# A change to a kernel

A Trainium2 kernel in raw Bass. Each change is traced through the code before it is run; then its result is given, and at the end why.

## The inputs

From the reference program:

~~~python
kernel_name = 'mk_gnn_preln_d1_gnn_r8_870089'
_drawn_inputs = setup_inputs
def setup_inputs(seed: int=0):
    np.random.seed(seed)
    _w = jnp.asarray
    def _rec_inputs():
        import jax
        import jax.numpy as jnp
        _gk = jax.random.key(seed)
        x = -0.000202 + 1 * jax.random.normal(jax.random.fold_in(_gk, 1), (6250, 128), jnp.float32)
        src = jax.random.randint(jax.random.fold_in(_gk, 2), (200000,), 0, 6250, jnp.int32)
        dst = jnp.minimum((6250 * jax.random.uniform(jax.random.fold_in(_gk, 3), (200000,)) ** 2.0).astype(jnp.int32), 49999)
        _o = jnp.argsort(dst, stable=True)
        src = src[_o]
        dst = dst[_o]
        edge_type_30 = jax.random.randint(jax.random.fold_in(_gk, 12), (200000,), 0, 30, jnp.int32)
        return (x, src, dst, edge_type_30)
    x, src, dst, edge_type_30 = _rec_inputs()
    def _L0_gnn_setup():
        import jax, jax.numpy as jnp
        import numpy as np
        N_NODES = 6250
        N_EDGES = 75000
        D_IN = 128
        D_OUT = 128
        NUM_REL = 10
        key = jax.random.key(seed)
        k_x, k_ei, k_et, k_w, k_b = jax.random.split(key, 5)
        x = jax.random.normal(k_x, (N_NODES, D_IN), dtype=jnp.float32)
        edge_index = jax.random.randint(k_ei, (2, N_EDGES), 0, N_NODES, dtype=jnp.int64)
        edge_types = jax.random.randint(k_et, (N_EDGES,), 0, 3 * NUM_REL, dtype=jnp.int64)
        bound = 1.0 / np.sqrt(D_IN)
        W = jax.random.uniform(k_w, (3, D_IN, D_OUT), minval=-bound, maxval=bound, dtype=jnp.float32)
        b = jax.random.uniform(k_b, (3, D_OUT), minval=-bound, maxval=bound, dtype=jnp.float32)
        return {'x': x, 'edge_index': edge_index, 'edge_types': edge_types, 'W': W, 'b': b}
    _L0_gnn_all = _L0_gnn_setup()
    _L0_gnn_in = {k: v for k, v in _L0_gnn_all.items() if k in ('W', 'b')}
    del _L0_gnn_all
    return {'x': x, 'src': src, 'dst': dst, 'edge_type_30': edge_type_30, 'L0_gnn_W': _L0_gnn_in['W'], 'L0_gnn_b': _L0_gnn_in['b']}
def setup_inputs(seed=0):
    import zlib
    import numpy as np
    out = dict(_drawn_inputs(seed))
    spreads = {}
    factors = {'L0_gnn_b': 3.052}
    for name, (base, spread) in spreads.items():
        noise = np.random.default_rng([zlib.crc32(name.encode()), seed]).standard_normal(out[name].shape)
        drawn = base * np.exp(spread * noise) if base else spread * noise
        out[name] = jnp.asarray(drawn.astype(out[name].dtype))
    for name, factor in factors.items():
        out[name] = (out[name] * factor).astype(out[name].dtype)
    return out
~~~

## The kernel

This version passes the check below. Lines that stand in the diff are not repeated here, as marked.

~~~python
from contextlib import ExitStack
import concourse.bass as bass
from concourse import mybir
F32 = mybir.dt.float32
BF16 = mybir.dt.bfloat16
I32 = mybir.dt.int32
ALU = mybir.AluOpType
ACT = mybir.ActivationFunctionType
# ... lines 9 to 15 stand in the diff
def kernel_body(
    nc: bass.Bass,
    x: bass.AP,
    src: bass.AP,
    dst: bass.AP,
    edge_type: bass.AP,
    W: bass.AP,
    b: bass.AP,
    out: bass.AP,
):
    N, D = x.shape
    E = src.shape[0]
    R = W.shape[0]
    RD = R * D
    BLOCKS = -(-N // P)
    NPAD = BLOCKS * P
    LAST_ROWS = N - (BLOCKS - 1) * P
    TILES = -(-E // P)
    LAST_EDGES = E - (TILES - 1) * P
    GROUPS = TILES // GROUP
    TAIL = TILES - GROUPS * GROUP
    assert GROUPS % RING == 0 and 0 < TAIL < GROUP and D == P
    SLABS = -(-TILES // P)
# ... lines 39 to 44 stand in the diff
    assert BLOCKS % XCH == 0
    CH = BLOCKS // XCH
    table = nc.dram_tensor("node_table", (R * NPAD, D), F32, kind="Internal").ap()
    with ExitStack() as ctx:
        def sb(name, shape, dt):
            return ctx.enter_context(nc.sbuf_tensor(name, shape, dt))
        def ps(name, shape, dt=F32):
            return ctx.enter_context(nc.psum_tensor(name, shape, dt))
# ... lines 53 to 64 stand in the diff
        b3 = sb("b3", [3, RD], F32)
        b_rest = sb("b_rest", [3, RD], F32)
        b_part = sb("b_part", [3, 3, RD], BF16)
        b_sum = sb("b_sum", [3, RD], F32)
        b_split = sb("b_split", [3, RD], BF16)
        ones3 = sb("ones3", [3, P], BF16)
        ident = sb("ident", [P, P], F32)
# ... lines 72 to 80 stand in the diff
        dst_col = sb("dst_col", [P, SLABS * P], F32)
        tile_min = sb("tile_min", [P, SLABS], F32)
        tile_max = sb("tile_max", [P, SLABS], F32)
        NG = GROUPS + 1
        edge_ends = sb("edge_ends", [1, 2, NG], F32)
# ... lines 86 to 115 stand in the diff
        centred = sem("centred")
        turned = sem("turned")
        relu_made = sem("relu_made")
        projected = sem("projected")
        y_copied = sem("y_copied")
        y_stored = [sem(f"y_stored{i}") for i in range(YBUF)]
# ... lines 122 to 127 stand in the diff
        sums_zeroed = sem("sums_zeroed")
        gathered = [sem(f"gathered{i}") for i in range(RING)]
        tail_gathered = sem("tail_gathered")
# ... lines 131 to 141 stand in the diff
        x_blocks = x[0:(BLOCKS - 1) * P, :].rearrange("(w p) f -> p w f", p=P)
# ... lines 143 to 167 stand in the diff
                    y_stored[w % YBUF], 16)
            for c in range(CH):
                sp.wait_ge(result_made, c + 1)
                w0, w1 = c * XCH, (c + 1) * XCH
                if c < CH - 1:
                    sp.dma_start(out_blocks[:, w0:w1, :], x_sb[:, w0:w1, :]).then_inc(result_stored, 16)
                else:
                    sp.dma_start(out_blocks[:, w0:w1 - 1, :], x_sb[:, w0:w1 - 1, :]).then_inc(result_stored, 16)
                    sp.dma_start(out[N - LAST_ROWS:N, :], x_sb[0:LAST_ROWS, w1 - 1, :]).then_inc(result_stored, 16)
            sp.wait_ge(result_stored, 16 * (CH + 1))
        @block.gpsimd
        def _(pool):
            pool.memset(x_sb[:, BLOCKS - 1, :], 0.0).then_inc(pads_set, 1)
            for rows in (src_rows, dst_rows, type_rows):
                pool.memset(rows[:, FULL_SLABS, :], 0).then_inc(pads_set, 1)
            pool.memset(ident[:, :], 0.0).then_inc(ident_made, 1)
# ... lines 184 to 200 stand in the diff
            pool.memset(sums[:, :, :], 0.0).then_inc(sums_zeroed, 1)
            def gather(slot, j, rows, landed):
                pool.indirect_dma_start(
                    msg[0:rows, slot, j, 0:D], None, table,
# ... lines 205 to 210 stand in the diff
                    pool.wait_ge(slots_free, r * RING + s + 1)
                    pool.sem_inc(groups_begun, 1)
                    for j in range(GROUP):
                        gather(s, j, P, gathered[s])
            pool.wait_ge(slots_free, GROUPS + 1)
            pool.wait_ge(idx_copied, GROUPS + 1)
            for j in range(TAIL):
                gather(0, j, P if j < TAIL - 1 else LAST_EDGES, tail_gathered)
        @block.scalar
        def _(act):
# ... lines 221 to 239 stand in the diff
                        act.wait_ge(projected, w - 1)
                    act.activation(hT[:, w % 2, :], ps_t[w % 2][:, :], ACT.Relu).then_inc(relu_made, 1)
                if w >= 1:
                    v = w - 1
                    act.wait_ge(projected, v + 1)
# ... lines 245 to 321 stand in the diff
            sum_windows(GROUPS, 0, tail_gathered, 16 * TAIL, TAIL, LAST_EDGES)
        @block.vector
        def _(dve):
            dve.memset(ones3[:, :], 1.0).then_inc(b_steps, 1)
            dve.wait_ge(consts_landed, 64)
            dve.wait_ge(ident_made, 2)
            dve.tensor_copy(b_part[:, 0, :], b3[:, :]).then_inc(b_steps, 1)
            dve.wait_ge(b_steps, 2)
            dve.tensor_tensor(b_rest[:, :], b3[:, :], b_part[:, 0, :], ALU.subtract).then_inc(b_steps, 1)
            dve.wait_ge(b_steps, 3)
            dve.tensor_copy(b_part[:, 1, :], b_rest[:, :]).then_inc(b_steps, 1)
            dve.wait_ge(b_steps, 4)
            dve.tensor_tensor(b_part[:, 2, :], b_rest[:, :], b_part[:, 1, :], ALU.subtract).then_inc(b_steps, 1)
            dve.wait_ge(b_steps, 5)
            dve.tensor_scalar(b_sum[:, :], b_part[:, 0, :], ident[0:3, 0:1], None, ALU.mult).then_inc(b_steps, 1)
            for i in (1, 2):
                dve.wait_ge(b_steps, 5 + i)
                dve.scalar_tensor_tensor(out=b_sum[:, :], in0=b_part[:, i, :], scalar=ident[0:3, i:i + 1],
# ... lines 340 to 437 stand in the diff
    import numpy as _np
    import concourse.bacc as _bacc
    from concourse import mybir as _mybir
    from concourse.bass_utils import run_bass_kernel_spmd as _run
    nc = _bacc.Bacc("TRN2", target_bir_lowering=False, num_devices=1)
    arrays, args = {}, []
    for name in _INS:
        a = _np.ascontiguousarray(inputs[name])
        arrays[f"in_{name}_dram"] = a
        args.append(nc.dram_tensor(f"in_{name}_dram", a.shape, _mybir.dt.from_np(a.dtype), kind="ExternalInput").ap())
    for i, (shape, dtype) in enumerate(_OUTS):
        dt = _mybir.dt.from_np(_np.dtype(dtype))
        args.append(nc.dram_tensor(f"out_{i}_dram", shape, dt, kind="ExternalOutput").ap())
    kernel_body(nc, *args)
    r = _run(nc, [arrays], core_ids=[0])
    got = tuple(r.results[0][f"out_{i}_dram"] for i in range(len(_OUTS)))
    return got[0]
~~~

## The check

Each version is built for the chip and then run in the instruction-level simulator with its race detector on. The run must end, and the outputs must be finite and agree with the reference within bounds. A version can fail by a data race, a semaphore race, a deadlock, NaN or inf, wrong values, a read of memory that it has not written, or a refusal by the build. The simulator fills memory that was never written with NaN and refuses most reads of bytes that still belong to an earlier tile.

## Change 1, to the kernel above

~~~diff
--- before.py
+++ after.py
@@ -9,7 +9,7 @@
 AX_X = mybir.AxisListType.X
 P = 128
 GROUP = 8
-RING = 5
+RING = 3
 REL_EDGE = 10
 EPS = 1e-5
 YBUF = 4
@@ -39,6 +39,9 @@
     FULL_SLABS = TILES // P
     REST_TILES = TILES - FULL_SLABS * P - 1
     DA = D + 1
+    NBUF = 8
+    ROWS_AT, DST_AT = 2, 5
+    DVE_SHARE = 2
     TPP = 4
     XCH = 7
     SLABS_E = -(-SLABS // TPP)
@@ -53,12 +56,12 @@
         def sem(name):
             return ctx.enter_context(nc.semaphore(name))
         x_sb = sb("x_sb", [P, BLOCKS, D], F32)
-        stats = sb("stats", [P, XCH, 6], F32)
+        stats = sb("stats", [P, BLOCKS, 6], F32)
         mv = sb("mv", [P, BLOCKS, 2], F32)
         var_eps = sb("var_eps", [P, BLOCKS], F32)
         std = sb("std", [P, BLOCKS], F32)
         rstd = sb("rstd", [P, BLOCKS], F32)
-        normed = sb("normed", [P, 4, D], F32)
+        normed = sb("normed", [P, NBUF, D], F32)
         hT = sb("hT", [P, 2, P], F32)
         y_sb = sb("y_sb", [P, YBUF, RD], F32)
         w_sb = sb("w_sb", [P, R, D], F32)
@@ -72,9 +75,8 @@
         src_rows = sb("src_rows", [P, SLABS, P], I32)
         dst_rows = sb("dst_rows", [P, SLABS, P], I32)
         type_rows = sb("type_rows", [P, SLABS, P], I32)
-        row_rows = sb("row_rows", [P, SLABS, P], I32)
-        rowf_rows = sb("rowf_rows", [P, SLABS, P], F32)
-        shift_rows = sb("shift_rows", [P, SLABS, P], I32)
+        rel_rows = sb("rel_rows", [P, SLABS, P], F32)
+        row_rows = sb("row_rows", [P, SLABS, P], F32)
         dstf_rows = sb("dstf_rows", [P, SLABS, P], F32)
         row_idx = sb("row_idx", [P, SLABS * P], I32)
         idx_ring = sb("idx_ring", [P, RING, GROUP], I32)
@@ -86,30 +88,36 @@
         ends_int = sb("ends_int", [1, 2, NG], I32)
         win_ends = sb("win_ends", [1, 2, NG], I32)
         win_count = sb("win_count", [1, NG], F32)
-        win_upto = sb("win_upto", [1, NG], F32)
+        extras = sb("extras", [1, NG], F32)
+        extras_upto = sb("extras_upto", [1, NG], F32)
         zeros1 = sb("zeros1", [1, NG], F32)
         plan = sb("plan", [1, NG, 3], I32)
         iota = sb("iota", [P, NPAD], F32)
-        onehot = sb("onehot", [P, GROUP, P], F32)
+        onehot = sb("onehot", [P, RING, GROUP, P], F32)
+        onehot_x = sb("onehot_x", [P, GROUP, P], F32)
         msg = sb("msg", [P, RING, GROUP, DA], F32)
         sums = sb("sums", [P, BLOCKS, DA], F32)
         deg = sb("deg", [P, BLOCKS], F32)
         rdeg = sb("rdeg", [P, BLOCKS], F32)
-        mean = sb("mean", [P, XCH, D], F32)
         ps_t = [ps(f"ps_t{i}", [P, P]) for i in range(2)]
         ps_y = [ps(f"ps_y{i}", [P, RD]) for i in range(2)]
         ps_e = [ps(f"ps_e{i}", [P, TPP * P]) for i in range(2)]
-        ps_sum = ps("ps_sum", [P, DA])
+        ps_first = [bank[:, 0:DA] for bank in (ps_y[0], ps_y[1], ps_e[0])]
+        ps_x = ps("ps_x", [P, DA])
         x_landed = [sem(f"x_landed{c}") for c in range(CH)]
         pads_set = sem("pads_set")
-        edges_landed = sem("edges_landed")
+        rows_landed = sem("rows_landed")
+        dst_landed = sem("dst_landed")
         consts_landed = sem("consts_landed")
         ident_made = sem("ident_made")
         iota_made = sem("iota_made")
         rows_made = sem("rows_made")
+        rows_turned = sem("rows_turned")
+        rows_copied = sem("rows_copied")
         b_steps = sem("b_steps")
         ends_made = sem("ends_made")
         stats_made = sem("stats_made")
+        mv_made = sem("mv_made")
         var_made = sem("var_made")
         std_made = sem("std_made")
         rstd_made = sem("rstd_made")
@@ -122,6 +130,7 @@
         edges_turned = sem("edges_turned")
         edges_copied = sem("edges_copied")
         ends_turned = sem("ends_turned")
+        ends_reduced = sem("ends_reduced")
         plan_steps = sem("plan_steps")
         plan_made = sem("plan_made")
         ones_set = sem("ones_set")
@@ -131,11 +140,14 @@
         groups_begun = sem("groups_begun")
         idx_copied = sem("idx_copied")
         slots_free = sem("slots_free")
+        sums_added = sem("sums_added")
         onehot_made = sem("onehot_made")
-        window_summed = sem("window_summed")
-        window_added = sem("window_added")
+        first_summed = sem("first_summed")
+        extra_made = sem("extra_made")
+        extra_summed = sem("extra_summed")
         rdeg_made = sem("rdeg_made")
         mean_made = sem("mean_made")
+        mean_scaled = sem("mean_scaled")
         result_made = sem("result_made")
         result_stored = sem("result_stored")
         block = ctx.enter_context(nc.Block())
@@ -143,25 +155,33 @@
         out_blocks = out[0:(BLOCKS - 1) * P, :].rearrange("(w p) f -> p w f", p=P)
         table_rows = table.rearrange("(g w p) f -> w p g f", g=R, p=P)
         PADS = 4
-        def edge_loads(eng, sb_rows, dram, twice):
+        def edge_loads(eng, sb_rows, dram, twice, landed):
             eng.dma_start(sb_rows[:, 0:FULL_SLABS, :],
-                          dram[0:FULL_SLABS * P * P].rearrange("(s p e) -> p s e", p=P, e=P)).then_inc(edges_landed, 16)
+                          dram[0:FULL_SLABS * P * P].rearrange("(s p e) -> p s e", p=P, e=P)).then_inc(landed, 16)
             rest = FULL_SLABS * P * P
             eng.dma_start(sb_rows[0:REST_TILES, FULL_SLABS, :],
-                          dram[rest:rest + REST_TILES * P].rearrange("(p e) -> p e", e=P)).then_inc(edges_landed, 16)
+                          dram[rest:rest + REST_TILES * P].rearrange("(p e) -> p e", e=P)).then_inc(landed, 16)
             last = dram[E - LAST_EDGES:E].rearrange("(a e) -> a e", a=1)
-            eng.dma_start(sb_rows[REST_TILES:REST_TILES + 1, FULL_SLABS, 0:LAST_EDGES], last).then_inc(edges_landed, 16)
+            eng.dma_start(sb_rows[REST_TILES:REST_TILES + 1, FULL_SLABS, 0:LAST_EDGES], last).then_inc(landed, 16)
             if twice:
                 eng.dma_start(sb_rows[REST_TILES:REST_TILES + 1, FULL_SLABS, LAST_EDGES:2 * LAST_EDGES],
-                              last).then_inc(edges_landed, 16)
+                              last).then_inc(landed, 16)
         assert 2 * LAST_EDGES == P
-        EDGE_DMAS = 10
         @block.sync
         def _(sp):
             sp.wait_ge(pads_set, PADS)
-            edge_loads(sp, dst_rows, dst, True)
-            edge_loads(sp, src_rows, src, False)
-            edge_loads(sp, type_rows, edge_type, False)
+            for c in range(CH):
+                w0, w1 = c * XCH, (c + 1) * XCH
+                if c < CH - 1:
+                    sp.dma_start(x_sb[:, w0:w1, :], x_blocks[:, w0:w1, :]).then_inc(x_landed[c], 16)
+                else:
+                    sp.dma_start(x_sb[:, w0:w1 - 1, :], x_blocks[:, w0:w1 - 1, :]).then_inc(x_landed[c], 16)
+                    sp.dma_start(x_sb[0:LAST_ROWS, w1 - 1, :], x[N - LAST_ROWS:N, :]).then_inc(x_landed[c], 16)
+                if c == 1:
+                    edge_loads(sp, type_rows, edge_type, False, rows_landed)
+                    edge_loads(sp, src_rows, src, False, rows_landed)
+                if c == 3:
+                    edge_loads(sp, dst_rows, dst, True, dst_landed)
             for w in range(BLOCKS):
                 sp.wait_ge(y_copied, w + 1)
                 sp.dma_start(table_rows[w], y_sb[:, w % YBUF, :].rearrange("p (g f) -> p g f", g=R)).then_inc(
@@ -184,17 +204,6 @@
             pool.wait_ge(ident_made, 1)
             pool.affine_select(out=ident[:, :], in_=ident[:, :], compare_op=ALU.not_equal, fill=1.0,
                                base=0, pattern=[[-1, P]], channel_multiplier=1).then_inc(ident_made, 1)
-            pool.wait_ge(edges_landed, 16 * EDGE_DMAS)
-            pool.tensor_scalar(row_rows[:, :, :], type_rows[:, :, :], float(REL_EDGE), float(NPAD),
-                               ALU.is_ge, ALU.mult).then_inc(rows_made, 1)
-            pool.tensor_scalar(shift_rows[:, :, :], type_rows[:, :, :], float(2 * REL_EDGE), float(NPAD),
-                               ALU.is_ge, ALU.mult).then_inc(rows_made, 1)
-            pool.wait_ge(rows_made, 2)
-            pool.tensor_tensor(row_rows[:, :, :], row_rows[:, :, :], shift_rows[:, :, :], ALU.add).then_inc(rows_made, 1)
-            pool.wait_ge(rows_made, 3)
-            pool.tensor_tensor(row_rows[:, :, :], row_rows[:, :, :], src_rows[:, :, :], ALU.add).then_inc(rows_made, 1)
-            pool.wait_ge(rows_made, 4)
-            pool.tensor_copy(rowf_rows[:, :, :], row_rows[:, :, :]).then_inc(rows_made, 1)
             pool.iota(iota[:, :], [[1, NPAD]], base=0, channel_multiplier=0,
                       allow_small_or_imprecise_dtypes=True).then_inc(iota_made, 1)
             pool.memset(msg[:, :, :, D:DA], 1.0).then_inc(ones_set, 1)
@@ -205,6 +214,7 @@
                     bass.IndirectOffsetOnAxis(ap=idx_ring[0:rows, slot, j:j + 1], axis=0)).then_inc(landed, 16)
             for i in range(YBUF):
                 pool.wait_ge(y_stored[i], 16 * len(range(i, BLOCKS, YBUF)))
+            pool.sem_inc(slots_free, RING)
             with pool.Fori(0, GROUPS // RING) as r:
                 for s in range(RING):
                     pool.wait_ge(idx_copied, r * RING + s + 1)
@@ -221,19 +231,12 @@
             act.dma_start(w_sb[:, :, :], W.rearrange("g k f -> k g f")).then_inc(consts_landed, 16)
             for i in range(3):
                 act.dma_start(b3[i:i + 1, :], b.rearrange("(a g) f -> a (g f)", a=1)).then_inc(consts_landed, 16)
-            act.wait_ge(pads_set, 1)
-            for c in range(CH):
-                w0, w1 = c * XCH, (c + 1) * XCH
-                if c < CH - 1:
-                    act.dma_start(x_sb[:, w0:w1, :], x_blocks[:, w0:w1, :]).then_inc(x_landed[c], 16)
-                else:
-                    act.dma_start(x_sb[:, w0:w1 - 1, :], x_blocks[:, w0:w1 - 1, :]).then_inc(x_landed[c], 16)
-                    act.dma_start(x_sb[0:LAST_ROWS, w1 - 1, :], x[N - LAST_ROWS:N, :]).then_inc(x_landed[c], 16)
             for w in range(BLOCKS + 1):
                 if w < BLOCKS and w % XCH == 0:
-                    c = w // XCH
-                    act.wait_ge(var_made, c + 1)
-                    act.activation(std[:, w:w + XCH], var_eps[:, w:w + XCH], ACT.Sqrt).then_inc(std_made, 1)
+                    for c in ([0, 1] if w == 0 else [w // XCH + 1] if w // XCH + 1 < CH else []):
+                        act.wait_ge(var_made, c + 1)
+                        act.activation(std[:, c * XCH:(c + 1) * XCH], var_eps[:, c * XCH:(c + 1) * XCH],
+                                       ACT.Sqrt).then_inc(std_made, 1)
                 if w < BLOCKS:
                     act.wait_ge(turned, w + 1)
                     if w >= 2:
@@ -245,77 +248,86 @@
                     if v >= YBUF:
                         act.wait_ge(y_stored[v % YBUF], 16 * (v // YBUF))
                     act.activation(y_sb[:, v % YBUF, :], ps_y[v % 2][:, :], ACT.Copy).then_inc(y_copied, 1)
-            act.wait_ge(edges_copied, 2 * SLABS_E)
+            act.wait_ge(rows_copied, SLABS_E)
             with act.Fori(0, GROUPS // RING) as r:
                 for s in range(RING):
-                    act.wait_ge(gathered[s], r * (16 * GROUP))
+                    act.wait_ge(slots_free, r * RING + s + 1)
                     act.activation(idx_ring[:, s, :], row_idx[:, bass.ds((r * RING + s) * GROUP, GROUP)],
                                    ACT.Copy).then_inc(idx_copied, 1)
-            act.wait_ge(gathered[0], GROUPS // RING * (16 * GROUP))
+            act.wait_ge(slots_free, GROUPS + 1)
             act.activation(idx_ring[:, 0, 0:TAIL], row_idx[:, GROUPS * GROUP:TILES], ACT.Copy).then_inc(idx_copied, 1)
             act.wait_ge(rdeg_made, 2)
-            for w in range(BLOCKS):
-                if w >= XCH:
-                    act.wait_ge(result_made, w // XCH)
-                act.activation(mean[:, w % XCH, :], sums[:, w, 0:D], ACT.Relu,
-                               scale=rdeg[:, w:w + 1]).then_inc(mean_made, 1)
+            for c in range(CH):
+                for w in range(c * XCH + DVE_SHARE, (c + 1) * XCH):
+                    last = act.activation(sums[:, w, 0:D], sums[:, w, 0:D], ACT.Relu, scale=rdeg[:, w:w + 1])
+                last.then_inc(mean_made, 1)
         @block.tensor
         def _(pe):
             pe.wait_ge(ident_made, 2)
-            def turn_edges(k, rows):
-                if k >= 2:
-                    pe.wait_ge(edges_copied, k - 1)
-                k0 = (k % SLABS_E) * TPP
-                n = min(TPP, SLABS - k0)
-                for i in range(n):
-                    last = pe.transpose(ps_e[k % 2][:, i * P:(i + 1) * P], rows[:, k0 + i, :], ident[:, :])
-                last.then_inc(edges_turned, 1)
-            pe.wait_ge(ends_made, 1)
-            for k in range(SLABS_E):
-                turn_edges(k, dstf_rows)
-            pe.wait_ge(rows_made, 5)
-            for k in range(SLABS_E, 2 * SLABS_E):
-                turn_edges(k, rowf_rows)
-            pe.wait_ge(ends_made, 3)
-            n = 2 * SLABS_E
-            for m, ends in enumerate((tile_min, tile_max)):
+            def turn(rows, turned_sem, copied_sem):
                 for k in range(SLABS_E):
-                    pe.wait_ge(edges_copied, n - 1)
-                    k0 = k * TPP
-                    for i in range(min(TPP, SLABS - k0)):
-                        last = pe.matmul(ps_e[n % 2][0:1, i * P:(i + 1) * P], ends[:, k0 + i:k0 + i + 1],
-                                         ident[:, :], start=True, stop=True)
-                    last.then_inc(edges_turned, 1)
-                    n += 1
+                    if k >= 2:
+                        pe.wait_ge(copied_sem, k - 1)
+                    for i in range(min(TPP, SLABS - k * TPP)):
+                        last = pe.transpose(ps_e[k % 2][:, i * P:(i + 1) * P], rows[:, k * TPP + i, :], ident[:, :])
+                    last.then_inc(turned_sem, 1)
+            def turn_ends():
+                for m, ends in enumerate((tile_min, tile_max)):
+                    for k in range(SLABS_E):
+                        n = m * SLABS_E + k
+                        if n < 2:
+                            pe.wait_ge(edges_copied, SLABS_E)
+                        else:
+                            pe.wait_ge(ends_reduced, n - 1)
+                        for i in range(min(TPP, SLABS - k * TPP)):
+                            last = pe.matmul(ps_e[n % 2][0:1, i * P:(i + 1) * P],
+                                             ends[:, k * TPP + i:k * TPP + i + 1], ident[:, :], start=True, stop=True)
+                        last.then_inc(ends_turned, 1)
             pe.wait_ge(consts_landed, 64)
-            pe.wait_ge(b_steps, 9)
             for w in range(BLOCKS + 1):
                 if w < BLOCKS:
                     pe.wait_ge(centred, w + 1)
                     if w >= 2:
                         pe.wait_ge(relu_made, w - 1)
-                    pe.transpose(ps_t[w % 2][:, :], normed[:, w % 4, :], ident[:, :]).then_inc(turned, 1)
+                    pe.transpose(ps_t[w % 2][:, :], normed[:, w % NBUF, :], ident[:, :]).then_inc(turned, 1)
                 if w >= 1:
                     v = w - 1
+                    if v == 0:
+                        pe.wait_ge(b_steps, 9)
                     if v >= 2:
                         pe.wait_ge(y_copied, v - 1)
                     pe.matmul(ps_y[v % 2][:, :], ones3[:, :], b_split[:, :], start=True, stop=False)
                     pe.wait_ge(relu_made, v + 1)
                     pe.matmul(ps_y[v % 2][:, :], hT[:, v % 2, :], w_sb[:, :, :].rearrange("k g f -> k (g f)"),
                               start=False, stop=True).then_inc(projected, 1)
+                if w == ROWS_AT * XCH:
+                    pe.wait_ge(rows_made, 3)
+                    turn(row_rows, rows_turned, rows_copied)
+                if w == DST_AT * XCH:
+                    pe.wait_ge(rows_copied, SLABS_E)
+                    pe.wait_ge(ends_made, 1)
+                    turn(dstf_rows, edges_turned, edges_copied)
+            pe.wait_ge(ends_made, 3)
+            turn_ends()
+            def sum_tiles(to, onehots, slot, tiles, last_rows):
+                for j in range(tiles):
+                    rows = P if j < tiles - 1 else last_rows
+                    last = pe.matmul(to, onehots[0:rows, j, :], msg[0:rows, slot, j, :],
+                                     start=(j == 0), stop=(j == tiles - 1))
+                return last
             def sum_windows(g, slot, landed, level, tiles, last_rows):
+                pe.wait_ge(onehot_made, g + 1)
+                pe.wait_ge(landed, level)
+                sum_tiles(ps_first[slot], onehot[:, slot, :, :], slot, tiles, last_rows).then_inc(first_summed, 1)
                 count = pe.value_load(plan[0:1, bass.ds(g, 1), 1:2], min_val=1, max_val=BLOCKS)
-                before = pe.value_load(plan[0:1, bass.ds(g, 1), 2:3], min_val=0, max_val=NG * BLOCKS)
-                with pe.Fori(0, count) as i:
-                    pe.wait_ge(onehot_made, before + i + 1)
-                    pe.wait_ge(landed, level)
-                    for j in range(tiles):
-                        rows = P if j < tiles - 1 else last_rows
-                        last = pe.matmul(ps_sum[:, :], onehot[0:rows, j, :], msg[0:rows, slot, j, :],
-                                         start=(j == 0), stop=(j == tiles - 1))
-                    last.then_inc(window_summed, 1)
+                with pe.If(count > 1):
+                    before = pe.value_load(plan[0:1, bass.ds(g, 1), 2:3], min_val=0, max_val=NG * BLOCKS)
+                    with pe.Fori(1, count) as i:
+                        pe.wait_ge(extra_made, before + i)
+                        sum_tiles(ps_x[:, :], onehot_x, slot, tiles, last_rows).then_inc(extra_summed, 1)
             pe.wait_ge(plan_made, 1)
             pe.wait_ge(ones_set, 1)
+            pe.wait_ge(y_copied, BLOCKS)
             with pe.Fori(0, GROUPS // RING) as r:
                 for s in range(RING):
                     sum_windows(r * RING + s, s, gathered[s], (r + 1) * (16 * GROUP), GROUP, P)
@@ -340,98 +352,135 @@
                                          in1=b_sum[:, :], op0=ALU.mult, op1=ALU.add).then_inc(b_steps, 1)
             dve.wait_ge(b_steps, 8)
             dve.tensor_copy(b_split[:, :], b_sum[:, :]).then_inc(b_steps, 1)
-            dve.wait_ge(edges_landed, 16 * EDGE_DMAS)
-            dve.tensor_copy(dstf_rows[:, :, :], dst_rows[:, :, :]).then_inc(ends_made, 1)
-            dve.wait_ge(ends_made, 1)
-            dve.tensor_reduce(tile_min[:, :], dstf_rows[:, :, :], AX_X, ALU.min).then_inc(ends_made, 1)
-            dve.tensor_reduce(tile_max[:, :], dstf_rows[:, :, :], AX_X, ALU.max).then_inc(ends_made, 1)
-            for k in range(2 * SLABS_E):
-                to = dst_col if k < SLABS_E else row_idx
-                k0 = (k % SLABS_E) * TPP * P
-                n = min(TPP * P, SLABS * P - k0)
-                dve.wait_ge(edges_turned, k + 1)
-                dve.tensor_copy(to[:, k0:k0 + n], ps_e[k % 2][:, 0:n]).then_inc(edges_copied, 1)
-            k = 2 * SLABS_E
+            def norm_stats(c):
+                w0, w1 = c * XCH, (c + 1) * XCH
+                dve.wait_ge(x_landed[c], 16 if c < CH - 1 else 32)
+                for w in range(w0, w1):
+                    dve.bn_stats(stats[:, w, :], x_sb[:, w, :]).then_inc(stats_made, 1)
+                dve.wait_ge(stats_made, w1)
+                for w in range(w0, w1):
+                    dve.bn_aggr(mv[:, w, :], stats[:, w, :]).then_inc(mv_made, 1)
+                dve.wait_ge(mv_made, w1)
+                dve.tensor_scalar(var_eps[:, w0:w1], mv[:, w0:w1, 1], EPS, None, ALU.add).then_inc(var_made, 1)
+            def norm(c):
+                w0, w1 = c * XCH, (c + 1) * XCH
+                dve.wait_ge(std_made, c + 1)
+                dve.reciprocal(rstd[:, w0:w1], std[:, w0:w1]).then_inc(rstd_made, 1)
+                dve.wait_ge(rstd_made, c + 1)
+                for w in range(w0, w1):
+                    if w >= NBUF:
+                        dve.wait_ge(turned, w - NBUF + 1)
+                    dve.tensor_scalar(normed[:, w % NBUF, :], x_sb[:, w, :], mv[:, w, 0:1], rstd[:, w:w + 1],
+                                      ALU.subtract, ALU.mult).then_inc(centred, 1)
+            def edge_rows():
+                dve.wait_ge(rows_landed, 16 * 6)
+                dve.tensor_scalar(rel_rows[:, :, :], type_rows[:, :, :], float(2 * REL_EDGE), None,
+                                  ALU.is_ge).then_inc(rows_made, 1)
+                dve.wait_ge(rows_made, 1)
+                dve.scalar_tensor_tensor(out=rel_rows[:, :, :], in0=type_rows[:, :, :], scalar=float(REL_EDGE),
+                                         in1=rel_rows[:, :, :], op0=ALU.is_ge, op1=ALU.add).then_inc(rows_made, 1)
+                dve.wait_ge(rows_made, 2)
+                dve.scalar_tensor_tensor(out=row_rows[:, :, :], in0=rel_rows[:, :, :], scalar=float(NPAD),
+                                         in1=src_rows[:, :, :], op0=ALU.mult, op1=ALU.add).then_inc(rows_made, 1)
+            def copy_turned(to, turned_sem, copied_sem):
+                for k in range(SLABS_E):
+                    k0 = k * TPP * P
+                    n = min(TPP * P, SLABS * P - k0)
+                    dve.wait_ge(turned_sem, k + 1)
+                    dve.tensor_copy(to[:, k0:k0 + n], ps_e[k % 2][:, 0:n]).then_inc(copied_sem, 1)
+            def tile_ends():
+                dve.wait_ge(dst_landed, 16 * 4)
+                dve.tensor_copy(dstf_rows[:, :, :], dst_rows[:, :, :]).then_inc(ends_made, 1)
+                dve.wait_ge(ends_made, 1)
+                dve.tensor_reduce(tile_min[:, :], dstf_rows[:, :, :], AX_X, ALU.min).then_inc(ends_made, 1)
+                dve.tensor_reduce(tile_max[:, :], dstf_rows[:, :, :], AX_X, ALU.max).then_inc(ends_made, 1)
+            norm_stats(0)
+            for c in range(CH):
+                if c + 1 < CH:
+                    norm_stats(c + 1)
+                norm(c)
+                if c == ROWS_AT - 1:
+                    edge_rows()
+                if c == ROWS_AT:
+                    copy_turned(row_idx, rows_turned, rows_copied)
+                if c == DST_AT - 1:
+                    tile_ends()
+                if c == DST_AT:
+                    copy_turned(dst_col, edges_turned, edges_copied)
             for m, op in enumerate((ALU.min, ALU.max)):
-                for kk in range(SLABS_E):
-                    t0 = kk * TPP * P
+                for k in range(SLABS_E):
+                    n = m * SLABS_E + k
+                    t0 = k * TPP * P
                     tiles = min(TPP * P, GROUPS * GROUP - t0)
-                    dve.wait_ge(edges_turned, k + 1)
+                    dve.wait_ge(ends_turned, n + 1)
                     last = dve.tensor_reduce(edge_ends[:, m, t0 // GROUP:(t0 + tiles) // GROUP],
-                                             ps_e[k % 2][0:1, 0:tiles].rearrange("a (g j) -> a g j", j=GROUP), AX_X, op)
-                    if kk == SLABS_E - 1:
+                                             ps_e[n % 2][0:1, 0:tiles].rearrange("a (g j) -> a g j", j=GROUP), AX_X, op)
+                    if k == SLABS_E - 1:
                         last = dve.tensor_reduce(edge_ends[:, m, GROUPS:NG],
-                                                 ps_e[k % 2][0:1, tiles:tiles + TAIL], AX_X, op)
-                    last.then_inc(edges_copied, 1)
-                    k += 1
+                                                 ps_e[n % 2][0:1, tiles:tiles + TAIL], AX_X, op)
+                    last.then_inc(ends_reduced, 1)
             def step(ins):
                 plan_count[0] += 1
                 ins.then_inc(plan_steps, 1)
                 dve.wait_ge(plan_steps, plan_count[0])
             plan_count = [0]
-            dve.wait_ge(edges_copied, k)
+            dve.wait_ge(ends_reduced, 2 * SLABS_E)
             step(dve.tensor_scalar(ends_int[:, :, :], edge_ends[:, :, :], 0.0, float(N - 1), ALU.max, ALU.min))
-            step(dve.tensor_scalar(win_ends[:, :, :], ends_int[:, :, :], P.bit_length() - 1, None, ALU.logical_shift_right))
-            step(dve.tensor_tensor(win_count[:, :], win_ends[:, 1, :], win_ends[:, 0, :], ALU.subtract))
-            step(dve.tensor_scalar(win_count[:, :], win_count[:, :], 1.0, None, ALU.add))
+            step(dve.tensor_scalar(win_ends[:, :, :], ends_int[:, :, :], P.bit_length() - 1, None,
+                                   ALU.logical_shift_right))
+            step(dve.tensor_tensor(extras[:, :], win_ends[:, 1, :], win_ends[:, 0, :], ALU.subtract))
             step(dve.memset(zeros1[:, :], 0.0))
-            step(dve.tensor_tensor_scan(win_upto[:, :], win_count[:, :], zeros1[:, :], 0.0, ALU.add, ALU.add))
-            step(dve.tensor_tensor(win_upto[:, :], win_upto[:, :], win_count[:, :], ALU.subtract))
+            step(dve.tensor_tensor_scan(extras_upto[:, :], extras[:, :], zeros1[:, :], 0.0, ALU.add, ALU.add))
             step(dve.tensor_copy(plan[:, :, 0], win_ends[:, 0, :]))
-            step(dve.tensor_copy(plan[:, :, 1], win_count[:, :]))
-            dve.tensor_copy(plan[:, :, 2], win_upto[:, :]).then_inc(plan_made, 1)
-            for c in range(CH):
-                w0, w1 = c * XCH, (c + 1) * XCH
-                dve.wait_ge(x_landed[c], 16 if c < CH - 1 else 32)
-                if c >= 1:
-                    dve.wait_ge(stats_made, c * 2 * XCH)
-                for w in range(w0, w1):
-                    dve.bn_stats(stats[:, w - w0, :], x_sb[:, w, :]).then_inc(stats_made, 1)
-                for w in range(w0, w1):
-                    dve.wait_ge(stats_made, c * 2 * XCH + XCH + 0)
-                    dve.bn_aggr(mv[:, w, :], stats[:, w - w0, :]).then_inc(stats_made, 1)
-                dve.wait_ge(stats_made, (c + 1) * 2 * XCH)
-                dve.tensor_scalar(var_eps[:, w0:w1], mv[:, w0:w1, 1], EPS, None, ALU.add).then_inc(var_made, 1)
-                dve.wait_ge(std_made, c + 1)
-                dve.reciprocal(rstd[:, w0:w1], std[:, w0:w1]).then_inc(rstd_made, 1)
-                dve.wait_ge(rstd_made, c + 1)
-                for w in range(w0, w1):
-                    if w >= 4:
-                        dve.wait_ge(turned, w - 3)
-                    dve.tensor_scalar(normed[:, w % 4, :], x_sb[:, w, :], mv[:, w, 0:1], rstd[:, w:w + 1],
-                                      ALU.subtract, ALU.mult).then_inc(centred, 1)
-            def add_windows(g, tiles):
-                first = dve.value_load(plan[0:1, bass.ds(g, 1), 0:1], min_val=0, max_val=BLOCKS - 1)
+            step(dve.tensor_scalar(plan[:, :, 1], extras[:, :], 1.0, None, ALU.add))
+            step(dve.tensor_tensor(plan[:, :, 2], extras_upto[:, :], extras[:, :], ALU.subtract))
+            dve.sem_inc(plan_made, 1)
+            def load_first(g):
+                return dve.value_load(plan[0:1, bass.ds(g, 1), 0:1], min_val=0, max_val=BLOCKS - 1)
+            def one_hots(to, g, w, made):
+                dve.tensor_tensor(
+                    to, dst_col[:, bass.ds(g * GROUP, GROUP)].unsqueeze(2).to_broadcast([P, GROUP, P]),
+                    iota[:, bass.ds(w * P, P)].unsqueeze(1).to_broadcast([P, GROUP, P]),
+                    ALU.is_equal).then_inc(made, 1)
+            def add(bank, w):
+                where = sums[:, bass.ds(w, 1), :].rearrange("p a f -> p (a f)")
+                dve.tensor_tensor(where, where, bank, ALU.add).then_inc(sums_added, 1)
+            def add_windows(g, slot):
+                first = load_first(g)
                 count = dve.value_load(plan[0:1, bass.ds(g, 1), 1:2], min_val=1, max_val=BLOCKS)
-                before = dve.value_load(plan[0:1, bass.ds(g, 1), 2:3], min_val=0, max_val=NG * BLOCKS)
-                with dve.Fori(0, count) as i:
-                    w = nc.s_assert_within(first + i, 0, BLOCKS - 1, skip_runtime_bounds_check_because=
-                                           "the plan's windows end at the last one: the dst behind it are clamped")
-                    dve.tensor_tensor(
-                        onehot[:, 0:tiles, :],
-                        dst_col[:, bass.ds(g * GROUP, tiles)].unsqueeze(2).to_broadcast([P, tiles, P]),
-                        iota[:, bass.ds(w * P, P)].unsqueeze(1).to_broadcast([P, tiles, P]),
-                        ALU.is_equal).then_inc(onehot_made, 1)
-                    dve.wait_ge(window_summed, before + i + 1)
-                    where = sums[:, bass.ds(w, 1), :].rearrange("p a f -> p (a f)")
-                    dve.tensor_tensor(where, where, ps_sum[:, :], ALU.add).then_inc(window_added, 1)
-                    dve.wait_ge(window_added, before + i + 1)
-            dve.wait_ge(plan_made, 1)
+                dve.wait_ge(first_summed, g + 1)
+                add(ps_first[slot], first)
+                with dve.If(count > 1):
+                    before = dve.value_load(plan[0:1, bass.ds(g, 1), 2:3], min_val=0, max_val=NG * BLOCKS)
+                    with dve.Fori(1, count) as i:
+                        w = nc.s_assert_within(first + i, 0, BLOCKS - 1, skip_runtime_bounds_check_because=
+                                               "the plan's windows end at the last one: the dst behind it are clamped")
+                        one_hots(onehot_x[:, :, :], g, w, extra_made)
+                        dve.wait_ge(extra_summed, before + i)
+                        add(ps_x[:, :], w)
             dve.wait_ge(iota_made, 1)
             dve.wait_ge(sums_zeroed, 1)
-            dve.sem_inc(slots_free, RING)
+            one_hots(onehot[:, 0, :, :], 0, load_first(0), onehot_made)
             with dve.Fori(0, GROUPS // RING) as r:
                 for s in range(RING):
-                    add_windows(r * RING + s, GROUP)
+                    nxt = (s + 1) % RING
+                    one_hots(onehot[:, nxt, :, :], r * RING + s + 1, load_first(r * RING + s + 1), onehot_made)
+                    add_windows(r * RING + s, s)
                     dve.sem_inc(slots_free, 1)
-            add_windows(GROUPS, TAIL)
+            add_windows(GROUPS, 0)
             dve.tensor_scalar(deg[:, :], sums[:, :, D], 1.0, None, ALU.max).then_inc(rdeg_made, 1)
             dve.wait_ge(rdeg_made, 1)
             dve.reciprocal(rdeg[:, :], deg[:, :]).then_inc(rdeg_made, 1)
+            dve.wait_ge(rdeg_made, 2)
             for c in range(CH):
-                dve.wait_ge(mean_made, (c + 1) * XCH)
-                dve.tensor_tensor(x_sb[:, c * XCH:(c + 1) * XCH, :], mean[:, :, :],
-                                  x_sb[:, c * XCH:(c + 1) * XCH, :], ALU.add).then_inc(result_made, 1)
+                w0, w1 = c * XCH, (c + 1) * XCH
+                for w in range(w0, w0 + DVE_SHARE):
+                    dve.tensor_scalar(sums[:, w, 0:D], sums[:, w, 0:D], rdeg[:, w:w + 1], 0.0,
+                                      ALU.mult, ALU.max).then_inc(mean_scaled, 1)
+                dve.wait_ge(mean_scaled, (c + 1) * DVE_SHARE)
+                dve.wait_ge(mean_made, c + 1)
+                dve.tensor_tensor(x_sb[:, w0:w1, :], sums[:, w0:w1, 0:D],
+                                  x_sb[:, w0:w1, :], ALU.add).then_inc(result_made, 1)
 _INS = ['x', 'src', 'dst', 'edge_type_30', 'L0_gnn_W', 'L0_gnn_b']
 _OUTS = [((6250, 128), 'float32')]
 def kernel(**inputs):
~~~

### Trace

**Step 1. The diff by hunk.**
- `RING` goes from 5 to 3. This sets the slots of `msg`, `idx_ring`, `onehot` and `gathered`.
- `NBUF`, `ROWS_AT`, `DST_AT` and `DVE_SHARE` are added.
- `stats` is per block and `normed` has 8 slots.
- `rel_rows` and F32 `row_rows` replace three buffers.
- `onehot` is ringed. `onehot_x` and `ps_x` are new. `ps_first` reuses `ps_y[0]`, `ps_y[1]` and `ps_e[0]`. `mean` and `ps_sum` go.
- Semaphores are split. `window_summed`/`window_added` become `first_summed`, `extra_made`, `extra_summed` and `sums_added`.
- Sync now issues x loads, then type and src after c=1, then dst after c=3.
- Pool loses its row arithmetic and now posts `slots_free += RING`.
- Scalar runs Sqrt one chunk ahead, waits on `slots_free`, and scales `sums` in place.
- Tensor interleaves the edge transposes, then sums the first window and the extras.
- Vector interleaves norm and edge work, writes a new plan, builds one-hots a group ahead, and adds without the old wait.

**Step 2. Shapes.** N=6250 gives BLOCKS=49, NPAD=6272, CH=7. E=200000 gives TILES=1563, LAST_EDGES=64, GROUPS=195, TAIL=3. 195 % 3 = 0, so the assert holds with 65 trips. SLABS=13, SLABS_E=4, FULL_SLABS=12, REST_TILES=26. `load_first` reaches g=195, the last entry of NG=196. The tail one-hots read `dst_col` columns 1560..1567 of 1664, all copied from padded rows.

**Step 3. Space.** The large SBUF buffers per partition are `x_sb` 25088, `sums` 25284, `iota` 25088, six row buffers 39936, `row_idx` and `dst_col` 13312, `msg` 12384, `onehot` 12288 and `onehot_x` 4096. The rest is near 35 KB, so the total stays well under 208 KiB. PSUM has 2+2+2+1 = 7 tensors, each within a 2 KiB bank. Both fit.

**Step 4. Can the interleaved prologue hang?** Sqrt at w=0 needs `var_made` 2. Vector issues `norm_stats(0)` and `norm_stats(1)` before `norm(0)`, so it arrives. At w=7 Scalar needs `var_made` 3, which comes from `norm_stats(2)` ahead of `norm(1)`. At w=14 Tensor has posted `turned` 15 and waits `rows_made` 3, which `edge_rows()` posts after `norm(1)`. For k=2 it waits `rows_copied` 1. Vector must finish `norm(2)` first, whose last wait is `turned >= 20-8+1 = 13`, already met. At w=35 the pattern repeats with `ends_made` 1 from c=4, and the last wait of `norm(5)` is `turned` 34. No cycle.

**Step 5. Loads and new operands.** `rows_landed` gets 3+3 DMAs, 96. `dst_landed` gets 4, 64. `x_landed[6]` gets 32. Every load that Sync issues follows `pads_set` 4. `rel_rows` is (type>=20), then adds (type>=10), giving 0, 1 or 2; times 6272 plus src is exact in fp32. Each step waits `rows_made` for the previous one. Arithmetic is right.

**Step 6. PSUM reuse before the groups.** `turn_ends` waits `edges_copied` 4, then `ends_reduced`. `plan_made` follows `ends_reduced` 8, so `ps_e[0]` is free. `pe.wait_ge(y_copied, BLOCKS)` frees both `ps_y` banks. These aliases are guarded.

**Step 7. Can `slots_free` be met by the wrong increment?** Pool adds 3 before any gather. Vector's first +1 follows `first_summed` 1, which follows a gather issued after Pool's +3. The increments are causally ordered. At group 3 Scalar needs 4, meaning group 0 is summed and its gather is finished, so `idx_ring` slot 0 is free. The tail needs 196 = 3+193, so group 192, the last user of slot 0, is done.

**Step 8. One-hot and bank rings.** One-hots of g+1 overwrite the slot of g-2. Vector has already waited `first_summed >= g` in `add_windows(g-1, ...)`, which covers g-2. Tensor writes `ps_first[0]` for group 3 after `onehot_made` 4. Those one-hots were issued after the adds of groups 0 and 1, and VectorE is strict FIFO, so the bank's read has ended. `onehot_x` is rewritten only after `extra_summed`. `ps_x` is rewritten only after an `extra_made` posted behind the add. These close.

**Step 9. Does anything order two adds into the same `sums` window?** The old code ended each add with `dve.wait_ge(window_added, before + i + 1)`. The new one is

`dve.tensor_tensor(where, where, bank, ALU.add).then_inc(sums_added, 1)`

and no printed line waits on `sums_added`. The density of dst is high near zero: window 0 holds about 0.143·200000 = 28600 edges, some 28 groups. So add 0 and add 1 both read and write `sums[:, 0, :]`.

Vector's order is one-hots(1), wait `first_summed` 1, add 0, `slots_free` +1, one-hots(2), wait `first_summed` 2, add 1. Could `first_summed` 2 prove add 0 complete? Tensor's group 1 waits `onehot_made` 2, posted by one-hots(1), which precedes add 0. The gathers of slot 1 depend on `slots_free` from Pool's initial 3. The chain does not contain add 0. In the middle, group 100's matmul waits `onehot_made` 101, posted before add 99, with the same gap.

**Step 10. Does queue order suffice?** The Trainium skill's VectorE page says the pipeline drain does not make a same-engine read-after-write safe, and that a semaphore or one intervening Vector operation removes the measured staleness. One-hots(2) lies between add 0 and add 1, so the chip might survive there, but no semaphore orders them.

At the end the intervening operation is missing too. Group 195 holds 320 edges, well inside window 48 (about 1700 edges), so count is 1 and the `If` body is skipped. Add 195 is then followed by

`dve.tensor_scalar(deg[:, :], sums[:, :, D], 1.0, None, ALU.max)`

which reads `sums[:, 48, D]`, just written, with no wait. The next line does wait, `dve.wait_ge(rdeg_made, 1)`, but only for `deg`. This is an unordered read-after-write under the skill's stated rule.

**Step 11. Remaining places.** Extras add to other windows. Add(first) precedes the extra one-hots, whose `extra_made` feeds `extra_summed`, so it is ordered. The last extra add and the next group's add share the gap of step 9. In the finale Scalar waits `rdeg_made` 2, posted behind all adds. Vector waits `mean_scaled` and `mean_made` before reading `sums`. The result stores follow.

**Step 12. Weighing.** Deadlock, space, bank aliases and semaphore mixing all close. What remains is the dropped self-wait on `sums`: consecutive adds to one window, and `deg` right behind the last add. It is present on every schedule for a detector that treats Vector's pipeline as needing a semaphore. The remaining doubt is whether the detector counts same-engine order as enough. The forecast is a data race on `sums`, met first at the second add to window 0.

Verdict before the run: it fails with a data race (chance of passing: 30 in 100).

### Result

The version failed with a data race.

~~~text
RaceCondition: Single-core race (core 0)
READ(sums) without proper synchronization with prior op WRITE(sums) which is DVE instruction #205, but this READ is only synchronized with DVE instructions through #204.
Prior Instruction I-1768 : DVE TensorTensor out=[dt.float32@sums_set:R[DVE_tmp_1773][[6321, 128], [1, 129]]] in=[dt.float32@sums_set:R[DVE_tmp_1773][[6321, 128], [1, 129]], dt.float32@ps_y0_set:[[384, 128], [1, 129]]] op=AluOpType.add  update:S[sums_added]++1
Current Instruction I-1882 : DVE TensorTensor out=[dt.float32@sums_set:R[DVE_tmp_1887][[6321, 128], [1, 129]]] in=[dt.float32@sums_set:R[DVE_tmp_1887][[6321, 128], [1, 129]], dt.float32@ps_y1_set:[[384, 128], [1, 129]]] op=AluOpType.add  update:S[sums_added]++1
~~~

## Trying a fix

Steps 9 and 10 found it: write I-1768 (DVE #205, bank `ps_y0`) and read I-1882 (bank `ps_y1`) are consecutive adds to `sums`, synchronized only through #204. A repair must wait on `sums_added` after every add, which also covers `deg`.

~~~diff
--- before.py
+++ after.py
@@ -443,14 +443,15 @@
                     iota[:, bass.ds(w * P, P)].unsqueeze(1).to_broadcast([P, GROUP, P]),
                     ALU.is_equal).then_inc(made, 1)
-            def add(bank, w):
+            def add(bank, w, level):
                 where = sums[:, bass.ds(w, 1), :].rearrange("p a f -> p (a f)")
                 dve.tensor_tensor(where, where, bank, ALU.add).then_inc(sums_added, 1)
+                dve.wait_ge(sums_added, level)
             def add_windows(g, slot):
                 first = load_first(g)
                 count = dve.value_load(plan[0:1, bass.ds(g, 1), 1:2], min_val=1, max_val=BLOCKS)
+                before = dve.value_load(plan[0:1, bass.ds(g, 1), 2:3], min_val=0, max_val=NG * BLOCKS)
                 dve.wait_ge(first_summed, g + 1)
-                add(ps_first[slot], first)
+                add(ps_first[slot], first, before + g + 1)
                 with dve.If(count > 1):
-                    before = dve.value_load(plan[0:1, bass.ds(g, 1), 2:3], min_val=0, max_val=NG * BLOCKS)
                     with dve.Fori(1, count) as i:
                         w = nc.s_assert_within(first + i, 0, BLOCKS - 1, skip_runtime_bounds_check_because=
@@ -458,5 +459,5 @@
                         one_hots(onehot_x[:, :, :], g, w, extra_made)
                         dve.wait_ge(extra_summed, before + i)
-                        add(ps_x[:, :], w)
+                        add(ps_x[:, :], w, before + g + i + 1)
             dve.wait_ge(iota_made, 1)
             dve.wait_ge(sums_zeroed, 1)
~~~

Before group g there are g first adds and `before` extra adds, so the levels `before + g + 1` and `before + g + i + 1` count exactly the adds issued. Each add then ends before the next add, the next one-hots and `deg`. A level one too high would deadlock, and the extra register arithmetic could trouble the build. A hidden second race, likely in the new finale, is the larger doubt; the traced waits there close. Chance of passing: 84 in 100.

The patched version passed the check.

The run confirms that the new waits remove the reported race without a deadlock; the patched version was not run on a chip. They cure the fault but order more than needed: "must wait on `sums_added` after every add" is too strong, since one group's adds go to distinct windows, so by the code one wait per group, for its last add, would do; that form was not run. The one-hots issued after an add now also wait for it, and each group now loads `before`. No run tested the `deg` read alone.

## Why change 1 failed

The deciding rule, as the message shows, is the detector's: on VectorE, same-engine order alone does not make a read-after-write safe, even with another operation between; the Trainium skill's VectorE page says of the chip that the pipeline drain does not make it safe. Before the change, `dve.wait_ge(window_added, before + i + 1)` closed every add, the last one before `deg` included. Chip harm is not run: one-hots stand between the reported adds, where the skill says one intervening operation removed the measured staleness. The `deg` read had neither, so the skill leaves it at risk.

The trace in hindsight. Step 9 decided it: it showed that `first_summed` 2 reaches back only to one-hots(1). Recounted and right: 28600 edges and some 28 groups for window 0, 320 edges in group 195, `turned` 13 and 34, 196 = 3+193.

The result settles step 12's doubt: same-engine order did not satisfy the detector. Step 10's second fault, the `deg` read behind add 195, is closed in the patched version by the `sums_added` wait that ends the last add; the message does not show it. Step 8 inferred a finished bank read from "VectorE is strict FIFO", which the Trainium skill states for queue order. In the patched version a wait on the add itself also backs that step.

To carry over. When a change drops the wait after a read-modify-write accumulation on VectorE, trace whether the next accumulation's wait depends on the previous add or only on an instruction issued before it. Check the first reader after the loop the same way.
